# A change to a kernel

A Trainium2 kernel in raw Bass. Each change is traced through the code before it is run; then its result is given, and at the end why.

## The inputs

From the reference program:

~~~python
kernel_name = 'mk_metaformer_d2_conv_nchw256_r4_e4d76e'
~~~

The reference program's inputs, by name, type and shape:

~~~text
x: float32 [8, 64, 24, 24]
L0_conv_w11: float32 [32, 64]
L0_conv_g1: float32 [32]
L0_conv_b1: float32 [32]
L0_conv_m1: float32 [32]
L0_conv_v1: float32 [32]
L0_conv_w12: float32 [64, 496]
L0_conv_g2: float32 [64]
L0_conv_b2: float32 [64]
L0_conv_m2: float32 [64]
L0_conv_v2: float32 [64]
L0_conv_wfc: float32 [64, 128]
L0_conv_bfc: float32 [64]
L0_ffn_Wr: float32 [64, 8]
L0_ffn_br: float32 [8]
L0_ffn_W1: float32 [8, 64, 128]
L0_ffn_b1: float32 [8, 128]
L0_ffn_W2: float32 [8, 128, 64]
L0_ffn_b2: float32 [8, 64]
L0_ffn_gamma: float32 [64]
L0_ffn_beta: float32 [64]
L1_conv_w: float32 [64, 64, 3, 3]
L1_ffn_Wg: float32 [64, 8]
L1_ffn_bg: float32 [8]
L1_ffn_W1: float32 [8, 64, 256]
L1_ffn_b1: float32 [8, 256]
L1_ffn_W2: float32 [8, 256, 64]
L1_ffn_b2: float32 [8, 64]
~~~

## The kernel

This version passes the check below. Parts that the changes do not touch are left out, as marked.

~~~python
from contextlib import ExitStack
import numpy as np
import concourse.bass as bass
from concourse import mybir
BATCH, CH, HT, WD = 8, 64, 24, 24
PIX = HT * WD
MID = 32
EXP = 8
F0 = 128
F1 = 256
HID = F1 // 128
PAIRS = BATCH // 2
COLS = PAIRS * PIX
BANK = 384
TILE = 128
# ... lines 16 to 18 left out
GROUPS = 2
GCH = NCH // GROUPS
GCOLS = COLS // GROUPS
GTILES = NT // GROUPS
GN = 2 * GTILES
PIECES = 4
PIECE = BANK // PIECES
STATS = 3
STAT = BANK // STATS
HALFPIX = PIX // 2
# ... lines 29 to 33 left out
CAPACITY = -(-BATCH * PIX * 5 // (4 * EXP))
# ... lines 35 to 38 left out
F32 = mybir.dt.float32
# ... lines 40 to 42 left out
ACT = mybir.ActivationFunctionType
AX = mybir.AxisListType.X
EARLY = {
    "center": 128, "piece_mean": STATS * 32, "bn1": 4, "bn2": 4, "bfc": 1, "stat_low": 1, "stat_rows": STATS * 128, "w11": 128,
    "l1_sum": 4 * 32, "w12": GT * CH, "half_rows": 4 * 128, "wfcy": 128, "wfcx": 128, "ident": 128,
# ... lines 48 to 55 stand in the diff
    "w1": EXP * F1, "w2": UNITS * CH,
}
def places(table):
    out, at = {}, 0
    for name, n in table.items():
# ... lines 61 to 63 left out
def chunk(c):
    return slice(c * BANK, (c + 1) * BANK)
# ... lines 66 to 75 left out
def pieces(c):
    out, a = [], c * BANK
    while a < (c + 1) * BANK:
        p, y0 = a // PIX, a % PIX // WD
        ny = min(HT - y0, ((c + 1) * BANK - a) // WD)
# ... lines 81 to 87 stand in the diff
SPANS = [(0, 512), (512, 512), (1024, 512), (1536, 512), (2048, 256)]
STEPS = len(SPANS) * TEAMS * BLOCKS
RING = 2
HELD = 4
BOTH_FROM = 7
# ... lines 93 to 97 left out
AMP_BANK = [2, 3]
Y_BANK = [4, 0]
FC_BANK = [5, 1]
# ... lines 101 to 103 left out
CONV_PAIR = [1, 2, 3, 3]
LOGIT_BANK = [5, 6]
TURN_BANK = [6, 7]
# ... lines 107 to 125 left out
ORDER = {
    "PE": """
        unread 9, center 0 0, center 0 1, root 0 0, center 0 2, center 0 3, spread 0 0, root 0 1, amplify 0, center 0 4, center 0 5, spread 0 1, spread 0 2,
        l1 0, root 0 2, amplify 1, turned 0, spread 0 3, spread 0 4, spread 0 5, turned 1, turned 2, l1 1, products 0 0, products 0 1, amplify 2, turned 3,
        l1 2, products 0 2, products 0 3, spread_l1 0, spread_l1 1, products 1 0, amplify 3, products 1 1, products 1 2, products 1 3, products 2 0, l1 3,
# ... lines 131 to 138 stand in the diff
        spread 3 5, mix 1, conv 2, mix 2, conv 3, mix 4, center 4 3, center 4 4, mix 2, center 4 5, mix 4, root 4 1, mix 6, spread 4 3, spread 4 4,
        mix 4, spread 4 5, mix 2, logits 1 0, logits 1 1, logits 1 2, mix 8, turn_all 1, mix 118,
    """,
    "ACT": """
# ... lines 143 to 149 stand in the diff
        moments 4 5, mix 10, gate 1 2, mix 60,
    """,
    "DVE": """
        constants, root 0 0, spread 0 0, root 0 1, spread 0 1, spread 0 2, l1 0, root 0 2, shifted 0, shifted 1, shifted 2, shifted 3, spread 0 3, spread 0 4,
        l1 1, shifted 4, shifted 5, spread 0 5, shifted 6, shifted 7, l1_split 0, shifted 8, shifted 9, l1_split 1, spread_l1 0, l1 2, shifted 10, shifted 11, shifted 12, shifted 13,
        shifted 14, shifted 15, shifted 16, shifted 17, shifted 18, shifted 19, shifted 20, l1 3, shifted 21, shifted 22, shifted 23, spread_l1 1, shifted 24,
        shifted 25, fc 0, l1_split 2, fc 1, l1_split 3, l1 4, shifted 26, shifted 27, shifted 28, shifted 29, shifted 30, shifted 31, shifted 32, spread_l1 2, spread_l1 3, shifted 33,
        shifted 34, shifted 35, shifted 36, shifted 37, fc 2, shifted 38, shifted 39, shifted 40, l1 5, shifted 41, shifted 42, shifted 43, shifted 44, l1_split 4,
        shifted 45, shifted 46, l1_split 5, shifted 47, root 1 0, fc 3, spread_l1 4, spread 1 0, spread_l1 5, spread 1 1, spread 1 2, fc 4, fc 5, center_w2, root 1 1, root 1 2,
        spread 1 3, spread 1 4, spread 1 5, router, down0 0 1, down0 1 1, root 2 0, spread 2 0, spread 2 1, spread 2 2, down0 2 1, down0 3 1, root 3 0, spread 3 0, spread 3 1, spread 3 2, root 2 1, conv 0, spread 2 3,
        spread 2 4, conv 1, spread 2 5, root 4 0, spread 4 0, spread 4 1, spread 4 2, root 3 1, gate 0 0, gate 0 1, gate 0 2, gate 0 3, turn_all 0,
        spread 3 3, spread 3 4, spread 3 5, conv 2, mix 1, conv 3, mix 1, root 4 1, mix 1, spread 4 3, spread 4 4, spread 4 5, mix 1, gate 1 0, gate 1 1,
        gate 1 2, gate 1 3, mix 1, turn_all 1, mix 15,
# ... lines 163 to 177 left out
def build(nc, x, early_in, mix0_in, late_in, gates_hbm, out):
# ... lines 179 to 182 left out
    with ctx:
        def sb(name, shape, dt=F32):
            return ctx.enter_context(nc.sbuf_tensor(name, shape, dt))
        def sem(name):
            return ctx.enter_context(nc.semaphore(name))
# ... lines 188 to 190 left out
        def E(name, rows=128):
            return early[0:rows, at_e[name][0]:at_e[name][1]]
        def M(name, rows=128):
            return mix0[0:rows, at_m[name][0]:at_m[name][1]]
        def L(name, rows=128):
            return late[0:rows, at_l[name][0]:at_l[name][1]]
        X = sb("X", [128, COLS])
        D = sb("D", [128, COLS])
        Q = sb("Q", [128, COLS])
        N = sb("N", [128, COLS])
# ... lines 201 to 204 left out
        rows = sb("rows", [32 * GCH, 6 + GROUPS, STAT], F32R)
# ... lines 206 to 209 left out
        unread = sb("unread", [128, 1])
# ... lines 211 to 221 left out
        w1sel = sb("w1sel", [128, PAIRS, 2, F0])
        h0 = amp_flat[:, 0:COLS].rearrange("p (s n) -> p s n", s=4)
        tmp = [D[:, 0:512], D[:, 512:1024]]
        w2sum = sb("w2sum", [128, EXP + 1])
        imsum = sb("imsum", [128, 2, PAIRS])
        msum = sb("msum", [128, 2, BATCH])
        r8 = sb("r8", [8, 16, 8])
        pick = sb("pick", [8, 2, 8])
        pickv = sb("pickv", [8, 4])
# ... lines 231 to 242 stand in the diff
                                    for q in range(5))
        gmx = sb("gmx", [128, 3, GN])
        apart = sb("apart", [128, 4, GN])
        gw_flat = yraw[:, 3 * GN * EXP:5 * GN * EXP]
        gT = yraw[0:96, 5 * GN * EXP:5 * GN * EXP + GCOLS // 3].rearrange("p (q n) -> p q n", q=3)
# ... lines 248 to 250 left out
        PS = ctx.enter_context(nc.psum_tensor("PS", [128, 8, 512], F32))
        def pair(k, n=BANK, lo=0, hi=128):
            return PS[lo:hi, 2 * k:2 * k + 2, 0:n]
        def psum(bank):
            return PS[:, bank, 0:BANK]
# ... lines 256 to 261 left out
        x_in = [sem(f"x_in{i}") for i in range(PAIRS)]
        first_ld, rows_ld, early_ld, mix0_ld, late_ld = sem("first_ld"), sem("rows_ld"), sem("early_ld"), sem("mix0_ld"), sem("late_ld")
        filled, still, second_x = sem("filled"), sem("still"), sem("second_x")
        bn_a, bn_b = sem("bn_a"), sem("bn_b")
        fold = sem("fold")
        epsset = sem("epsset")
        root = sem("root")
        rows_zero, sel_zero, sel_done = sem("rows_zero"), sem("sel_zero"), sem("sel_done")
        LN = [{k: sem(f"ln{i}_{k}") for k in
               ("centered", "squared", "copied", "summed", "rooted", "inverted", "spread", "normed")}
              for i in range(5)]
        amp_mm, amp_done = sem("amp_mm"), sem("amp_done")
        moved_in = [sem(f"moved_in{i}") for i in range(SLOTS)]
        moved_sw = [sem(f"moved_sw{i}") for i in range(SLOTS)]
        l1_mm, l1_max, l1_inv, l1_sq, l1_bc = sem("l1_mm"), sem("l1_max"), sem("l1_inv"), sem("l1_sq"), sem("l1_bc")
        l1_high, l1_rows, half_done = sem("l1_high"), sem("l1_rows"), sem("half_done")
        turned_mm, gram_done, y_mm, y_copied = sem("turned_mm"), sem("gram_done"), sem("y_mm"), sem("y_copied")
# ... lines 279 to 286 stand in the diff
        conv_mm, x3_done = sem("conv_mm"), sem("x3_done")
        lg_mm, gt, gt_act = sem("lg_mm"), sem("gt"), sem("gt_act")
        gT_mm, gT_done = sem("gT_mm"), sem("gT_done")
        gates_out = [sem(f"gates_out{g}") for g in range(GROUPS)]
        gB_in = [[sem(f"gB_in{q}_{k}") for k in range(len(GATE_LOADS[q]))] for q in range(len(SPANS))]
        f1_mm, f1_act = sem("f1_mm"), sem("f1_act")
        f1_out, o_mul, o_add = sem("f1_out"), sem("o_mul"), sem("o_add")
        stored = sem("stored")
# ... lines 295 to 306 left out
        def shift_group(queue, landed, c, t, parts):
            n = GT * c + t
            queue.wait_ge(amp_done, 2 * c + 2)
            if n >= SLOTS:
                queue.wait_ge(gram_done, 2 * (n - SLOTS) + 2)
            for s in parts:
# ... lines 313 to 318 stand in the diff
            sp.dma_start(X[0:64, 0:PIX], xv[0, 0]).then_inc(x_in[0], 16)
            sp.dma_start(early[:, 0:at_e["stat_rows"][0]], early_in[:, 0:at_e["stat_rows"][0]]).then_inc(first_ld, 16)
            sp.dma_start(early[:, at_e["stat_rows"][0]:at_e["l1_sum"][0]], early_in[:, at_e["stat_rows"][0]:at_e["l1_sum"][0]]).then_inc(rows_ld, 16)
            for p in range(2, PAIRS):
                sp.dma_start(X[0:64, p * PIX:(p + 1) * PIX], xv[p, 0]).then_inc(x_in[p], 16)
            sp.dma_start(early[:, at_e["l1_sum"][0]:], early_in[:, at_e["l1_sum"][0]:]).then_inc(early_ld, 16)
            sp.dma_start(mix0[:, :], mix0_in).then_inc(mix0_ld, 16)
# ... lines 326 to 354 left out
            sp.wait_ge(f0_mm, 4 * PAIRS)
# ... lines 356 to 366 left out
        def _(pe):
            spare = [(4, filled, 1)]
            def center(i, c):
# ... lines 370 to 387 left out
                else:
# ... lines 389 to 391 left out
                    if i == 4:
                        pe.wait_ge(x3_done, images_for(c))
                        if g == 1:
                            pe.wait_ge(x3_done, PAIRS)
                    if k < 2 and i > 2:
                        pe.wait_ge(LN[i - 1]["normed"], GCH * g + k + 2)
                    if (i, c) == (3, 2):
                        pe.wait_ge(f0_act, 4 * PAIRS)
# ... lines 400 to 403 left out
            def unread(n):
# ... lines 405 to 409 left out
            def warm(n, conv_read=0):
# ... lines 411 to 417 left out
            def root_(i, b):
# ... lines 419 to 421 left out
                if i == 2:
                    pe.wait_ge(f0_act, (10, 4 * PAIRS)[b])
# ... lines 424 to 427 left out
                for k in range(STATS):
                    for j, c in enumerate(cs):
                        a = c * BANK + k * STAT
                        mm = pe.matmul(PS[32 * j:32 * j + 32, bank, BANK:BANK + STAT], mean[:, k], Q[:, a:a + STAT],
                                       start=k == 0, stop=k == STATS - 1, skip_group_check=True)
                mm.then_inc(LN[i]["summed"], 1)
            def spread(i, c):
# ... lines 435 to 449 left out
                for k in range(STATS):
                    mm = pe.matmul(PS[:, ln_bank(i, c), k * STAT:(k + 1) * STAT], stat_sel[:, cs.index(c), k],
                                   rows[:, ROWS_AT[i] + b, :], start=True, stop=True, skip_group_check=True)
                mm.then_inc(LN[i]["spread"], 1)
# ... lines 454 to 462 left out
            def l1(c):
# ... lines 464 to 466 left out
                for half in range(2):
                    for k in range(PIECES):
                        mm = pe.matmul(PS[32 * k:32 * k + 32, AMP_BANK[0], BANK:BANK + PIECE], w[:, half], amp[:, c, half, k * PIECE:(k + 1) * PIECE],
                                       start=half == 0, stop=half == 1, skip_group_check=True)
                mm.then_inc(l1_mm, 1)
# ... lines 472 to 482 left out
            def products(c, t):
# ... lines 484 to 489 left out
                for half in range(2):
                    mm = pe.matmul(PS[64 * half:64 * half + 64, Y_BANK[c % 2], 0:BANK], w, gram[:, 2 * (t % 2) + half, :],
                                   start=t == 0, stop=t == GT - 1, skip_group_check=True)
                mm.then_inc(y_mm, 1)
                if t == GT - 1 and Y_BANK[c % 2] == spare[-1][0]:
                    spare.append((4, y_copied, c + 1))
            def spread_l1(c):
# ... lines 497 to 504 left out
                for k in range(PIECES):
                    mm = pe.matmul(PS[:, FC_BANK[c % 2], k * PIECE:(k + 1) * PIECE], half_sel[:, k], rl1rows[:, c % 2, :], start=True, stop=True,
                                   skip_group_check=True)
                mm.then_inc(l1_bc, 1)
            def fc(c):
# ... lines 510 to 512 left out
            def route_logits():
                pe.wait_ge(mix0_ld, 16)
                pe.wait_ge(rt, RT_SUM)
                for a in range(2):
                    mm = pe.matmul(PS[0:8, 4, 0:8], msum[:, a, :], M("wr"), start=a == 0, stop=a == 1)
                mm.then_inc(rt_pe, 1)
            def route_loads():
                pe.wait_ge(rt, RT_SOFT1)
                pe.matmul(PS[0:8, 4, 8:16], M("ones8", 8)[:, 0:8], r8[:, 4, :], start=True, stop=True).then_inc(rt_pe, 1)
            def route_picks():
# ... lines 523 to 547 stand in the diff
                    pe.wait_ge(f0_act, same[-1] + 1)
                if n < 8:
                    pe.wait_ge(LN[1]["normed"], NCH)
                for j in range(2):
                    a = p * PIX + j * HALFPIX
                    for half in range(2):
                        q = slice(64 * half, 64 * half + 64)
                        mm = pe.matmul(PS[:, 2 * hidden0_pair(n + half) + j, 0:HALFPIX], w1sel[q, p, k, :], N[q, a:a + HALFPIX],
                                       start=True, stop=True)
                        if j == 1:
                            mm.then_inc(f0_mm, 1)
                if n == 0:
# ... lines 560 to 569 stand in the diff
                    for half in range(2):
                        mm = pe.matmul(PS[64 * half:64 * half + 64, 4 + j, 0:HALFPIX], w2sel[:, PAIRS * half + p, k, :],
                                       h0[:, 2 * k + half, j * HALFPIX:(j + 1) * HALFPIX], start=k == 0, stop=k == 1,
                                       skip_group_check=True)
                mm.then_inc(f0_out, 1)
                if k == 1:
                    spare.append((4, f0_res, p + 1))
            def conv(p):
                pe.wait_ge(late_ld, 16)
                pe.wait_ge(LN[3]["normed"], chunks_for(p))
                if p == 0:
                    pe.wait_ge(f0_act, 4 * PAIRS)
                elif p == 1:
                    pe.wait_ge(f0_res, PAIRS)
# ... lines 584 to 589 left out
                for tap in range(TAPS):
                    dy, dx = tap // 3, tap % 3
                    for half in range(2):
                        q = slice(64 * half, 64 * half + 64)
                        for j in range(2):
                            o = 64 * (half ^ j)
                            mm = pe.matmul(PS[o:o + 64, 2 * CONV_PAIR[p] + j, 0:HALFPIX], w[q, tap, :],
                                           iv[q, j * ROWS + dy:j * ROWS + dy + ROWS, dx:dx + WD],
                                           start=tap == 0, stop=tap == TAPS - 1, skip_group_check=True)
                mm.then_inc(conv_mm, 1)
                if CONV_PAIR[p] == 2:
                    spare.append((4, x3_done, p + 1))
            def logits(g, k):
                pe.wait_ge(late_ld, 16)
                pe.wait_ge(x3_done, PAIRS // GROUPS * (g + 1))
                pe.wait_ge(LN[4]["normed"], GCH * (g + 1) if g else k + 1)
                for t in tiles(GCH * g + k):
                    n = 2 * (t - GTILES * g)
                    mm = pe.matmul(PS[:, LOGIT_BANK[g], EXP * n:EXP * (n + 2)], N[:, t * TILE:(t + 1) * TILE], L("wg"), start=True, stop=True)
                if k == GCH - 1:
                    mm.then_inc(lg_mm, 1)
            def turn_all(g):
# ... lines 612 to 616 left out
                for t in range(GTILES):
                    mm = pe.matmul(PS[32 * (t % 3):32 * (t % 3) + 32, TURN_BANK[g], t // 3 * TILE:(t // 3 + 1) * TILE],
                                   gw_flat[:, 2 * EXP * t:2 * EXP * (t + 2)], E("ident"), start=True, stop=True, skip_group_check=True)
                mm.then_inc(gT_mm, 3)
            def hidden(q, g, b):
# ... lines 622 to 625 left out
                if n < RING:
                    pe.wait_ge(x3_done, PAIRS // GROUPS)
# ... lines 628 to 631 left out
                for half in range(2):
                    rows = slice(64 * half, 64 * half + 64)
                    for r in range(TEAM):
                        u = (TEAM * g + r) * F1 + 64 * b
                        mm = pe.matmul(PS[64 * r:64 * r + 64, 2 * ring(n) + half, 0:w], L("w1")[rows, u:u + 64], N[rows, a:a + w],
                                       start=True, stop=True, skip_group_check=True)
                mm.then_inc(f1_mm, 1)
            def down(q, g, b):
# ... lines 640 to 643 left out
                if b == 0:
# ... lines 645 to 647 left out
                    elif m == 0:
                        pe.wait_ge(x3_done, PAIRS // GROUPS)
# ... lines 650 to 653 left out
                u = (BLOCKS * g + b) * CH
                for r in range(TEAM):
                    rows = slice(64 * r, 64 * r + 64)
                    for half in range(2):
                        mm = pe.matmul(PS[64 * half:64 * half + 64, down_bank(m) + r, 0:w], L("w2")[rows, u:u + CH],
                                       hid(n, half)[rows, 0:w], start=b == 0, stop=b == BLOCKS - 1, skip_group_check=True)
# ... lines 660 to 666 stand in the diff
                if name in part:
                    part[name](*at)
        @block.scalar
        def _(act):
            def load_table(function):
                act.activation(unread[:, :], eps[:, 0:1], function)
            def constants():
                for p in range(PAIRS):
# ... lines 675 to 678 left out
                act.activation(bnw[:, 0:1], E("bn1")[:, 3:4], ACT.Sqrt, bias=eps[:, 1:2]).then_inc(bn_a, 1)
                act.activation(bnw[:, 4:5], E("bn2")[:, 3:4], ACT.Sqrt, bias=eps[:, 1:2]).then_inc(bn_a, 1)
# ... lines 681 to 690 left out
            def copy(i, c):
                act.wait_ge(LN[i]["centered"], c + 1)
                act.activation(cols(D, c), psum(ln_bank(i, c)), ACT.Copy).then_inc(LN[i]["copied"], 1)
            def root_(i, b):
# ... lines 695 to 697 left out
                act.activation(roots[0:n, ROWS_AT[i] + b, :], PS[0:n, sums_bank(i, b), BANK:BANK + STAT], ACT.Sqrt,
                               bias=eps[0:n, e:e + 1]).then_inc(LN[i]["rooted"], 1)
# ... lines 700 to 703 left out
            def amplify(c):
                act.wait_ge(fold, 2)
                for half in range(2):
                    act.wait_ge(amp_mm, 2 * c + half + 1)
                    act.activation(amp[:, c, half, :], psum(AMP_BANK[half]), ACT.Relu, bias=bnw[:, 3:4],
                                   scale=bnw[:, 2:3]).then_inc(amp_done, 1)
            def l1(c):
# ... lines 711 to 715 left out
                act.activation(rl1high[:, :], rl1sq[:, c % 2, :], ACT.Copy, scale=E("stat_low")).then_inc(l1_high, 1)
            def products(c, t):
                if t == GT - 1:
                    act.wait_ge(y_mm, GT * (c + 1))
                    act.activation(cols(yraw, c), psum(Y_BANK[c % 2]), ACT.Copy).then_inc(y_copied, 1)
            def fc(c):
                act.wait_ge(y_scaled, c + 1)
                act.activation(cols(yraw, c), cols(yraw, c), ACT.Relu, bias=bnw[:, 7:8], scale=bnw[:, 6:7]).then_inc(y_act, 1)
            def router():
                act.wait_ge(rt, RT_L1)
                act.activation(r8[:, 3, :], r8[:, 0, :], ACT.Exp, bias=r8[:, 1, 0:1], accum_out=r8[:, 2, 0:1]).then_inc(rt_act, 1)
                act.wait_ge(rt, RT_L2)
                act.activation(r8[:, 7, :], r8[:, 6, :], ACT.Exp, accum_out=r8[:, 2, 1:2]).then_inc(rt_act, 1)
# ... lines 729 to 761 stand in the diff
                    act.activation(apart[:, 1, :], apart[:, 0, :], ACT.Tanh, scale=0.5).then_inc(gt_act, 1)
            def hidden(q, g, b):
                n = (TEAMS * q + g) * BLOCKS + b
                w = SPANS[q][1]
                act.wait_ge(late_ld, 16)
                if n < HELD:
                    act.wait_ge(f0_out, 2 * PAIRS)
                else:
                    act.wait_ge(f1_out, n - HELD + 1)
                act.wait_ge(f1_mm, n + 1)
                act.activation(h2[n // 2 % 2][:, 2 * (n % 2):2 * (n % 2) + 2, 0:w], pair(ring(n), w), ACT.Gelu,
# ... lines 773 to 779 stand in the diff
                    part[name](*at)
            a, n = SPANS[-1]
            act.wait_ge(o_add, EXP * len(SPANS))
            act.dma_start(ov[1][:, PAIRS - 1, a - (PAIRS - 1) * PIX:], X[64:128, a:a + n]).then_inc(stored, 16)
        @block.gpsimd
        def _(pool):
# ... lines 786 to 791 left out
            for j in range(GCH):
                one = slice(32 * j, 32 * j + 32)
# ... lines 794 to 801 left out
                        pool.wait_ge(moved_in[behind % SLOTS], landed_by(behind))
                    if (c, t) == (1, GT - 1):
                        pool.wait_ge(still, 1)
                    shift_group(pool, moved_sw, c, t, (2, 3))
# ... lines 806 to 831 stand in the diff
            ve.memset(eps[:, 1:2], 1e-5).then_inc(epsset, 1)
            ve.memset(fill[:, :], 0.0).then_inc(filled, 1)
            ve.memset(rows[:, :, :].bitcast(F32), 0.0).then_inc(rows_zero, 1)
            ve.wait_ge(rows_zero, 1)
            last = moved[MID * 3:MID * 4, :, :, :].rearrange("p (r t) h n -> p t r (h n)", t=GT)
            ve.memset(last[:, GT - 1], 0.0).then_inc(still, 1)
            step = {}
            def then(ins, s=rt):
                ins.then_inc(s, 1)
                step[s.name] = step.get(s.name, 0) + 1
                ve.wait_ge(s, step[s.name])
            def constants():
                ve.wait_ge(first_ld, 16)
                ve.wait_ge(bn_a, 2)
                for k, name in enumerate(("bn1", "bn2")):
# ... lines 847 to 850 left out
                    ve.tensor_tensor(bnw[:, o + 2:o + 3], bnw[:, o + 1:o + 2], g, ALU.mult).then_inc(bn_b, 1)
                    ve.wait_ge(bn_b, 3 * k + 2)
                    ve.tensor_tensor(bnw[:, o + 1:o + 2], bnw[:, o + 2:o + 3], m, ALU.mult).then_inc(bn_b, 1)
# ... lines 854 to 877 left out
            def high_and_low(i, b, n, y):
                then(ve.tensor_scalar(high[0:n], y, E("stat_low")[0:n], None, ALU.mult), root)
                ve.tensor_tensor(rows[0:n, ROWS_AT[i] + b, :], y, high[0:n].bitcast(F32), ALU.subtract).then_inc(LN[i]["inverted"], 1)
            def spread(i, c):
                ve.wait_ge(LN[i]["spread"], c + 1)
                if i == 2:
                    ve.wait_ge(f0_res, images_for(c))
                    ve.scalar_tensor_tensor(out=cols(N, c), in0=psum(ln_bank(i, c)), scalar=M("gamma"), in1=cols(D, c),
                                            op0=ALU.mult, op1=ALU.mult).then_inc(LN[2]["normed"], 1)
                    ve.wait_ge(LN[2]["normed"], c + 1)
                    ve.scalar_tensor_tensor(out=cols(X, c), in0=cols(N, c), scalar=M("beta"), in1=cols(X, c),
                                            op0=ALU.add, op1=ALU.add).then_inc(x2_done, 1)
# ... lines 890 to 907 left out
                else:
                    ve.tensor_tensor(cols(N, c), psum(ln_bank(i, c)), cols(D, c), ALU.mult).then_inc(LN[i]["normed"], 1)
            def l1(c):
# ... lines 911 to 915 left out
                ve.tensor_scalar(rl1[:, :], PS[0:32 * PIECES, AMP_BANK[0], BANK:BANK + PIECE], 1e-12, None, ALU.max).then_inc(l1_max, 1)
# ... lines 917 to 924 left out
            def shifted(n):
# ... lines 926 to 937 left out
                ve.tensor_tensor(gram[:, 2 * (t % 2) + half, :], src, amp[:, c, half, :],
                                 ALU.mult).then_inc(gram_done, 1)
            def spread_l1(c):
                ve.wait_ge(y_copied, c + 1)
                ve.wait_ge(l1_bc, c + 1)
                ve.tensor_tensor(cols(yraw, c), psum(FC_BANK[c % 2]), cols(yraw, c), ALU.mult).then_inc(y_scaled, 1)
            def fc(c):
                ve.wait_ge(fc_mm, c + 1)
                ve.scalar_tensor_tensor(out=cols(X, c), in0=psum(FC_BANK[c % 2]), scalar=E("bfc"), in1=cols(X, c),
# ... lines 947 to 958 stand in the diff
                ve.wait_ge(mix0_ld, 16)
                ve.wait_ge(LN[1]["normed"], NCH)
                each = [128, 2, 2, PAIRS]
                then(ve.tensor_tensor(msum[:, :, :].rearrange("p a (h b) -> p a h b", h=2), imsum[:, :, :].unsqueeze(2).to_broadcast(each),
                                      M("half").rearrange("p (h b) -> p h b", h=2).unsqueeze(1).to_broadcast(each), ALU.mult))
                assert step[rt.name] == RT_SUM
                ve.wait_ge(rt_pe, 1)
                then(ve.scalar_tensor_tensor(out=r8[:, 0, :], in0=PS[0:8, 4, 0:8], scalar=1.0 / PIX, in1=M("br", 8),
                                             op0=ALU.mult, op1=ALU.add))
                then(ve.tensor_reduce(r8[:, 1, 0:1], r8[:, 0, :], AX, ALU.max, negate=True))
                assert step[rt.name] == RT_L1
                ve.wait_ge(rt_act, 1)
                then(ve.reciprocal(r8[:, 1, 1:2], r8[:, 2, 0:1]))
                then(ve.tensor_scalar(r8[:, 4, :], r8[:, 3, :], r8[:, 1, 1:2], None, ALU.mult))
                assert step[rt.name] == RT_SOFT1
                ve.wait_ge(rt_pe, 2)
                then(ve.reciprocal(r8[:, 10, :], PS[0:8, 4, 8:16]))
                then(ve.tensor_scalar(r8[:, 10, :], r8[:, 10, :], CAPACITY / PIX, 1.0, ALU.mult, ALU.min))
                then(ve.tensor_tensor(r8[:, 5, :], r8[:, 4, :], r8[:, 10, :], ALU.mult))
                then(ve.max(best8[:, :], r8[:, 5, :]))
# ... lines 979 to 1026 stand in the diff
                    ve.scalar_tensor_tensor(out=icols(D, p), in0=pair(2, HALFPIX), scalar=b2sel[:, p:p + 1],
                                            in1=icols(N, p), op0=ALU.add, op1=ALU.add).then_inc(f0_res, 1)
            def conv(p):
                ve.wait_ge(conv_mm, p + 1)
                for j in range(2):
                    a = p * PIX + j * HALFPIX
                    for lo, hi in ([(0, 128)], [(0, 64), (64, 128)])[j]:
                        o = 64 * j - lo if j else 0
                        last = ve.scalar_tensor_tensor(out=X[lo:hi, a:a + HALFPIX], in0=PS[o:o + hi - lo, 2 * CONV_PAIR[p] + j, 0:HALFPIX],
                                                       scalar=1.0 / TAPS, in1=X[lo:hi, a:a + HALFPIX], op0=ALU.mult, op1=ALU.add)
                last.then_inc(x3_done, 1)
            def gate(g, k):
                wide = [128, GN, EXP]
                order = L("order").unsqueeze(1).to_broadcast(wide)
# ... lines 1041 to 1075 left out
            def turn_all(g):
# ... lines 1077 to 1079 left out
                ve.tensor_copy(gT[:, :, :], PS[0:96, TURN_BANK[g], 0:3 * TILE].rearrange("p (q n) -> p q n", q=3)).then_inc(gT_done, 3)
            def down(q, g, b):
# ... lines 1082 to 1091 left out
                for r in range(TEAM):
                    e = TEAM * g + r
                    ve.scalar_tensor_tensor(out=tmp[r][:, 0:w], in0=PS[:, down_bank(m) + r, 0:w], scalar=L("b2")[:, e:e + 1],
                                            in1=gB[q % 2][:, e, 0:w], op0=ALU.add, op1=ALU.mult).then_inc(o_mul, 1)
                for r in range(TEAM):
# ... lines 1097 to 1099 left out
                    ve.tensor_tensor(X[:, a:a + w], tmp[r][:, 0:w], X[:, a:a + w], ALU.add).then_inc(o_add, 1)
# ... lines 1101 to 1107 left out
    return np.concatenate([a, a], axis=0)
def column(v):
    return np.reshape(v, (-1, 1))
# ... lines 1111 to 1137 left out
def packed(v):
# ... lines 1139 to 1141 left out
        for half in range(2):
# ... lines 1143 to 1148 left out
        for half in range(2):
# ... lines 1150 to 1157 left out
    diag = np.zeros((8, BATCH, 2), np.float32)
    diag[np.arange(8), np.arange(8)] = 1
    early = pack(EARLY, {
        "center": blockdiag(np.eye(CH, dtype=np.float32) - np.float32(1 / CH)),
        "piece_mean": np.reshape(piece_mean, (128, -1)),
        "stat_rows": np.reshape(stat_rows, (128, -1)),
        "stat_low": np.reshape(np.repeat([[0, 1]] * 4, 16), (128, 1)).astype(np.float32),
        "ident": np.eye(128, dtype=np.float32),
        "turned": turned,
        "w11": halves(np.concatenate([v["L0_conv_w11"].T] * 4, axis=1)),
        "bn1": np.concatenate([np.stack([v[f"L0_conv_{q}1"] for q in "gbmv"], axis=1)] * 4, axis=0),
        "bn2": halves(np.stack([v[f"L0_conv_{q}2"] for q in "gbmv"], axis=1)),
        "bfc": halves(column(v["L0_conv_bfc"])),
        "l1_sum": np.reshape(l1_sum, (128, -1)),
        "half_rows": np.reshape(half_rows, (128, -1)),
        "w12": gram_weights(v["L0_conv_w12"]),
        "wfcy": blockdiag(v["L0_conv_wfc"][:, 0:CH].T),
        "wfcx": blockdiag(v["L0_conv_wfc"][:, CH:2 * CH].T),
    })
# ... lines 1177 to 1184 stand in the diff
        "b2": v["L0_ffn_b2"],
# ... lines 1186 to 1192 stand in the diff
        "wg": np.reshape(wg, (128, -1)),
        "bg": np.stack([v["L1_ffn_bg"]] * 128),
        "order": np.stack([EXP - np.arange(EXP, dtype=np.float32)] * 128),
        "b1": v["L1_ffn_b1"].reshape(TEAMS, TEAM, BLOCKS, 64).transpose(1, 3, 0, 2).reshape(128, -1),
        "b2": halves(v["L1_ffn_b2"].T),
        "w1": halves(v["L1_ffn_W1"].transpose(1, 0, 2)),
        "w2": v["L1_ffn_W2"].reshape(TEAMS, TEAM, BLOCKS, 64, CH).transpose(1, 3, 0, 2, 4).reshape(128, -1),
    })
    return early, mix0, late
def kernel(**inputs):
    import concourse.bacc as bacc
    from concourse.bass_utils import run_bass_kernel_spmd
    v = {name: np.asarray(a) for name, a in inputs.items()}
    early, mix0, late = packed(v)
    arrays = {"x_in": np.ascontiguousarray(v["x"]), "early_in": early, "mix0_in": mix0, "late_in": late}
# ... lines 1208 to 1213 left out
~~~

## The check

Each version is built for the chip and then run in the instruction-level simulator with its race detector on. The run must end, and the outputs must be finite and agree with the reference within bounds. A version can fail by a data race, a semaphore race, a deadlock, NaN or inf, wrong values, a read of memory that it has not written, or a refusal by the build. The simulator fills memory that was never written with NaN and refuses most reads of bytes that still belong to an earlier tile.

## Change 1, to the kernel above

~~~diff
--- before.py
+++ after.py
@@ -48,8 +48,8 @@
     "turned": GT * 128,
 }
 MIX0 = {
-    "wr": EXP, "br": EXP, "iota": EXP, "eye8": 8, "diag": 16, "half": BATCH,
-    "ones8": 128, "b2": CH, "gamma": 1, "beta": 1, "w1": EXP * F0, "w2b1": EXP * (CH + 1),
+    "wr": EXP, "br": EXP, "mine": 1, "diag": 16, "half": BATCH,
+    "ones8": 128, "b2": CH, "gamma": 1, "beta": 1, "b1": F0, "w1": EXP * F0, "w2": EXP * CH,
 }
 LATE = {
     "conv": TAPS * CH, "wg": 2 * EXP, "bg": EXP, "order": EXP, "b1": UNITS, "b2": EXP,
@@ -81,7 +81,8 @@
         out.append((p, y0, ny))
         a += ny * WD
     return out
-RT_SUM, RT_L1, RT_SOFT1, RT_PICKED, RT_L2, RT_IDX, RT_DIFF, RT_WD, RT_WB, RT_WDT, RT_B2 = 1, 3, 5, 11, 12, 13, 15, 21, 22, 23, 24
+RT_SUM, RT_L1, RT_SOFT1, RT_PICKED, RT_L2, RT_IDX, RT_HOT, RT_DIFF, RT_B1, RT_WD, RT_WB, RT_WDT, RT_B2 = 1, 3, 5, 11, 12, 13, 14, 16, 17, 20, 21, 23, 24
+B1_AT, WEIGHT_AT, B2_AT = 400, 416, 432
 GT_LOGITS, GT_APART, GT_ALL = 1, 9, 18
 GATE_PIECES = 4
 FAR = 3e38
@@ -131,8 +132,8 @@
         products 2 1, amplify 4, products 2 2, fc 0, fc 1, spread_l1 2, spread_l1 3, l1 4, products 2 3, products 3 0, amplify 5, products 3 1, products 3 2,
         products 3 3, center 1 0, center 1 1, fc 2, products 4 0, l1 5, products 4 1, products 4 2, center 1 2, products 4 3, fc 3, products 5 0, products 5 1,
         root 1 0, products 5 2, products 5 3, spread_l1 4, spread 1 0, spread_l1 5, spread 1 1, spread 1 2, fc 4, fc 5, center 1 3, center 1 4, center 1 5,
-        root 1 1, root 1 2, warm 2, spread 1 3, spread 1 4, unread 3, spread 1 5, warm 2, route_logits, warm 2, route_loads, warm 2, route_picks, warm 4,
-        hidden0 0, weights, unread 5, hidden0 2, bias, down0 0 0, hidden0 4, down0 0 1, hidden0 6, down0 1 0, hidden0 8, down0 1 1, hidden0 10, root 2 0, down0 2 0, hidden0 12, down0 2 1, spread 2 0, spread 2 1, hidden0 14, spread 2 2,
+        root 1 1, root 1 2, warm 2, spread 1 3, spread 1 4, unread 3, spread 1 5, warm 2, route_logits, warm 2, route_loads, warm 2, route_picks, warm 2, first_bias, warm 1,
+        hidden0 0, weights, hidden0 2, bias, down0 0 0, hidden0 4, down0 0 1, hidden0 6, down0 1 0, hidden0 8, down0 1 1, hidden0 10, root 2 0, down0 2 0, hidden0 12, down0 2 1, spread 2 0, spread 2 1, hidden0 14, spread 2 2,
         center 3 0, center 3 1, center 3 2, down0 3 0, down0 3 1, root 3 0, unread 3, root 2 1, spread 3 0, spread 3 1, spread 3 2, conv 0,
         spread 2 3, spread 2 4, conv 1, center 4 0, spread 2 5, center 3 3, center 4 1, center 4 2, center 3 4, root 4 0, center 3 5, unread 3, root 3 1,
         spread 4 0, spread 4 1, warm 2 1, spread 4 2, mix 1, logits 0 0, logits 0 1, mix 1, logits 0 2, mix 7, turn_all 0, spread 3 3, spread 3 4,
@@ -143,7 +144,7 @@
         constants, moments 0 0, root 0 0, moments 0 1, moments 0 2, moments 0 3, root 0 1, amplify 0, moments 0 4, moments 0 5, root 0 2, amplify 1, amplify 2,
         l1 0, l1 1, products 0 3, amplify 3, products 1 3, fc 0, fc 1, amplify 4, l1 2, l1 3, products 2 3, amplify 5, products 3 3, fc 2, fc 3, moments 1 0,
         moments 1 1, moments 1 2, l1 4, l1 5, root 1 0, products 4 3, products 5 3, fc 4, fc 5, moments 1 3, moments 1 4, moments 1 5, root 1 1, root 1 2,
-        router, select 0, hidden0 0, select_scaled 0, hidden0 1, hidden0 2, hidden0 3, select 1, hidden0 4, hidden0 5, select_scaled 1, hidden0 6, hidden0 7,
+        router, hidden0 0, hidden0 1, hidden0 2, hidden0 3, hidden0 4, hidden0 5, hidden0 6, hidden0 7,
         hidden0 8, hidden0 9, moments 2 0, moments 2 1, moments 2 2, hidden0 10, hidden0 11, hidden0 12, hidden0 13, hidden0 14, hidden0 15, table 0,
         moments 3 0, square 3 1, square 3 2, copy 3 1, copy 3 2, moments 2 3, root 3 0, moments 2 4, moments 2 5, root 2 1, moments 4 0, square 3 3,
         moments 4 1, square 4 2, copy 4 2, copy 3 3, root 4 0, moments 3 4, moments 3 5, root 3 1, table 1, mix 3, gate 0 2, mix 7, moments 4 3, moments 4 4,
@@ -231,12 +232,13 @@
         pickd = sb("pickd", [8, 2, BATCH, 2])
         pickb = sb("pickb", [128, BATCH * 2])
         picki = sb("picki", [1, BATCH * 2], I32)
+        hot = sb("hot", [8, 2, BATCH * 2])
+        b1sel = sb("b1sel", [128, BATCH * 2])
         best8 = sb("best8", [8, EXP])
         expert8 = sb("expert8", [8, EXP], mybir.dt.uint32)
         wdT = sb("wdT", [8, 8])
         b2sel = sb("b2sel", [128, PAIRS])
         w2sel = sb("w2sel", [128, BATCH, 2, CH])
-        w2b1sel = sb("w2b1sel", [128, 4 * PAIRS, CH + 1])
         img = sb("img", [128, PAIRS, PADN])
         gB_odd = sb("gB_odd", [128, EXP * 512])
         lg, key, gcmp, gw, pick1 = (yraw[:, q * GN * EXP:(q + 1) * GN * EXP].rearrange("p (n e) -> p n e", e=EXP)
@@ -279,8 +281,7 @@
         y_scaled, y_act, fc_mm, x1_done = sem("y_scaled"), sem("y_act"), sem("fc_mm"), sem("x1_done")
         rt, rt_pe, rt_act = sem("rt"), sem("rt_pe"), sem("rt_act")
         w2_less = sem("w2_less")
-        sel_w1, sel_w1p, sel_w2, sel_b1 = sem("sel_w1"), sem("sel_w1p"), sem("sel_w2"), sem("sel_b1")
-        sel_w2p, sel_b1p = sem("sel_w2p"), sem("sel_b1p")
+        sel_w1, sel_w2 = sem("sel_w1"), sem("sel_w2")
         f0_mm, f0_act, f0_out, f0_res = sem("f0_mm"), sem("f0_act"), sem("f0_out"), sem("f0_res")
         x2_done = sem("x2_done")
         img0 = sem("img0")
@@ -313,6 +314,11 @@
                 d = shift_of(t, s)
                 rows = MID // 2 if d == MID // 2 else MID
                 queue.dma_start(moved[MID * s:MID * s + rows, n % SLOTS, :, :], amp[64 * (s // 2) + d:64 * (s // 2) + d + rows, c, :, :]).then_inc(landed[n % SLOTS], 16)
+        def chosen(engine):
+            out = []
+            for n in range(0, 2 * BATCH, 4):
+                out += nc.values_load_multi_w_load_instructions(picki[0:1, n:n + 4], engines=(engine,), min_val=0, max_val=EXP - 1)[1]
+            return out
         block = ctx.enter_context(nc.Block())
         @block.sync
         def _(sp):
@@ -523,25 +529,25 @@
                 pe.wait_ge(rt, RT_PICKED)
                 pe.matmul(PS[:, 4, 16:32], M("ones8", 8), pickd[:, 0, :, :].rearrange("p b c -> p (b c)"),
                           start=True, stop=True).then_inc(rt_pe, 1)
+            def first_bias():
+                pe.wait_ge(rt, RT_HOT)
+                pe.matmul(PS[:, 5, B1_AT:B1_AT + 2 * BATCH], M("b1", 8), hot[:, 0, :], start=True, stop=True, skip_group_check=True).then_inc(rt_pe, 1)
             def weights():
                 pe.wait_ge(rt, RT_WD)
-                pe.matmul(PS[:, 5, 32:48], M("ones8", 8), pickd[:, 1, :, :].rearrange("p b c -> p (b c)"),
-                          start=True, stop=True)
-                pe.matmul(PS[0:8, 5, 0:8], r8[:, 14, :], M("eye8", 8), start=True, stop=True,
-                          skip_group_check=True).then_inc(rt_pe, 1)
+                pe.matmul(PS[:, 5, WEIGHT_AT:WEIGHT_AT + 2 * BATCH], M("ones8", 8), pickd[:, 1, :, :].rearrange("p b c -> p (b c)"),
+                          start=True, stop=True, skip_group_check=True).then_inc(rt_pe, 1)
             def bias():
                 pe.wait_ge(rt, RT_WDT)
                 pe.wait_ge(w2_less, 4)
                 for half in range(2):
-                    mm = pe.matmul(PS[64 * half:64 * half + 64, 5, 16:16 + PAIRS], M("b2", 8), wdT[:, PAIRS * half:PAIRS * half + PAIRS],
+                    mm = pe.matmul(PS[64 * half:64 * half + 64, 5, B2_AT:B2_AT + PAIRS], M("b2", 8), wdT[:, PAIRS * half:PAIRS * half + PAIRS],
                                    start=True, stop=True, skip_group_check=True)
                 mm.then_inc(rt_pe, 1)
             def hidden0(n):
                 p, k = n // 4, n // 2 % 2
                 if n % 2:
                     return
-                pe.wait_ge(sel_w1, 2 * p + k + 1)
-                pe.wait_ge(sel_w1p, 2 * p + k + 1)
+                pe.wait_ge(sel_w1, 2 * (2 * p + k) + 2)
                 pe.wait_ge(LN[1]["normed"], chunks_for(p))
                 same = [m for m in range(n) for half in range(2) if hidden0_pair(m) == hidden0_pair(n + half)]
                 if same:
@@ -560,10 +566,10 @@
                     spare.append((4, rt, RT_IDX))
             def down0(p, k):
                 pe.wait_ge(f0_act, 4 * p + 2 * k + 2)
-                pe.wait_ge((sel_w2, sel_w2p)[p // 2], 2 * (2 * (p % 2) + 1) + k + 1)
+                pe.wait_ge(sel_w2, 2 * (2 * p + k) + 2)
                 if k == 0:
                     if p == 0:
-                        pe.wait_ge(rt, RT_B2)
+                        pe.wait_ge(rt, RT_HOT)
                     else:
                         pe.wait_ge(f0_res, p)
                 for j in range(2):
@@ -660,7 +666,7 @@
                 mm.then_inc(f1_out, 1)
             part = {"center": center, "root": root_, "spread": spread, "amplify": amplify, "l1": l1, "turned": turned,
                     "products": products, "spread_l1": spread_l1, "fc": fc, "route_logits": route_logits, "route_loads": route_loads,
-                    "route_picks": route_picks, "weights": weights, "bias": bias, "unread": unread, "warm": warm, "hidden0": hidden0,
+                    "route_picks": route_picks, "first_bias": first_bias, "weights": weights, "bias": bias, "unread": unread, "warm": warm, "hidden0": hidden0,
                     "down0": down0, "conv": conv, "logits": logits, "turn_all": turn_all, "hidden": hidden,
                     "down": down}
             for name, *at in order("PE"):
@@ -729,33 +735,15 @@
                 load_table(ACT.Gelu)
                 act.wait_ge(rt, RT_DIFF)
                 act.activation(r8[:, 12, 1:2], r8[:, 12, 0:1], ACT.Tanh, scale=0.5).then_inc(rt_act, 1)
-            def select(p):
-                act.wait_ge(rt, RT_IDX)
-                act.wait_ge(w2_less, 4)
-                w2b1 = M("w2b1").rearrange("p (e n) -> p e n", e=EXP)
-                for half in range(2):
-                    b = PAIRS * half + p
-                    for k in range(2):
-                        n = 2 * (2 * p + half) + k
-                        e = act.value_load(picki[0:1, 2 * b + k:2 * b + k + 1], min_val=0, max_val=EXP - 1)
-                        act.activation(w2b1sel[:, n, :], w2b1[:, bass.ds(e, 1), :], ACT.Copy).then_inc(sel_b1, 1)
-            def select_scaled(p):
-                for half in range(2):
-                    b = PAIRS * half + p
-                    for k in range(2):
-                        n = 2 * (2 * p + half) + k
-                        act.wait_ge(sel_b1, n + 1)
-                        act.wait_ge(rt, RT_WB)
-                        wk = pickb[:, 2 * b + k:2 * b + k + 1]
-                        act.activation(w2sel[:, b, k, :], w2b1sel[:, n, 0:CH], ACT.Copy, scale=wk).then_inc(sel_w2, 1)
             def hidden0(n):
                 p, k, half = n // 4, n // 2 % 2, n % 2
                 act.wait_ge(f0_mm, n + 1)
-                act.wait_ge((sel_b1, sel_b1p)[p // 2], 2 * (2 * (p % 2) + half) + k + 1)
+                act.wait_ge(rt, RT_B1)
                 if n >= 4:
                     act.wait_ge(f0_out, 2 * (p - 1) + k + 1)
+                n_of = 2 * (PAIRS * half + p) + k
                 act.activation(two(h0[:, 2 * k + half, :]), pair(hidden0_pair(n), HALFPIX), ACT.Gelu,
-                               bias=w2b1sel[:, 2 * (2 * p + half) + k, CH:CH + 1]).then_inc(f0_act, 1)
+                               bias=b1sel[:, n_of:n_of + 1]).then_inc(f0_act, 1)
             def gate(g, k):
                 if k == 2:
                     act.wait_ge(gt, GT_ALL * g + GT_APART)
@@ -773,7 +761,7 @@
                                bias=L("b1")[:, BLOCKS * g + b:BLOCKS * g + b + 1]).then_inc(f1_act, 1)
             part = {"constants": constants, "moments": moments, "square": square, "copy": copy, "root": root_, "table": table,
                     "amplify": amplify, "l1": l1,
-                    "products": products, "fc": fc, "router": router, "select": select, "select_scaled": select_scaled, "hidden0": hidden0, "gate": gate,
+                    "products": products, "fc": fc, "router": router, "hidden0": hidden0, "gate": gate,
                     "hidden": hidden}
             for name, *at in order("ACT"):
                 if name in part:
@@ -806,26 +794,14 @@
             pool.wait_ge(img0, 1)
             pool.wait_ge(mix0_ld, 16)
             pool.wait_ge(rt, RT_IDX)
+            w1 = M("w1").rearrange("p (e f) -> p e f", e=EXP)
+            experts = chosen(mybir.EngineType.Pool)
             for p in range(PAIRS):
-                b = PAIRS + p
-                w1 = M("w1").rearrange("p (e f) -> p e f", e=EXP)
                 for k in range(2):
-                    e = pool.value_load(picki[0:1, 2 * b + k:2 * b + k + 1], min_val=0, max_val=EXP - 1)
-                    pool.tensor_copy(w1sel[64:128, p, k, :], w1[64:128, bass.ds(e, 1), :]).then_inc(sel_w1p, 1)
-            pool.wait_ge(sel_w1p, 2 * PAIRS)
-            pool.wait_ge(w2_less, 4)
-            w2b1 = M("w2b1").rearrange("p (e n) -> p e n", e=EXP)
-            for p in range(PAIRS // 2, PAIRS):
-                for half in range(2):
-                    b = PAIRS * half + p
-                    for k in range(2):
-                        n = 2 * (2 * (p - PAIRS // 2) + half) + k
-                        e = pool.value_load(picki[0:1, 2 * b + k:2 * b + k + 1], min_val=0, max_val=EXP - 1)
-                        pool.tensor_copy(w2b1sel[:, 2 * PAIRS + n, :], w2b1[:, bass.ds(e, 1), :]).then_inc(sel_b1p, 1)
-                        pool.wait_ge(sel_b1p, n + 1)
-                        pool.wait_ge(rt, RT_WB)
-                        wk = pickb[:, 2 * b + k:2 * b + k + 1]
-                        pool.tensor_scalar(w2sel[:, b, k, :], w2b1sel[:, 2 * PAIRS + n, 0:CH], wk, None, ALU.mult).then_inc(sel_w2p, 1)
+                    for half in range(2):
+                        rows = slice(64 * half, 64 * half + 64)
+                        e = experts[2 * (2 * p + k) + half]
+                        pool.tensor_copy(w1sel[rows, p, k, :], w1[rows, bass.ds(e, 1), :]).then_inc(sel_w1, 1)
         @block.vector
         def _(ve):
             ve.memset(eps[:, 0:1], 1e-6)
@@ -947,12 +923,12 @@
                                         op0=ALU.add, op1=ALU.add).then_inc(x1_done, 1)
             def center_w2():
                 ve.wait_ge(mix0_ld, 16)
-                w2b1 = M("w2b1").rearrange("p (e n) -> p e n", e=EXP)
-                ve.tensor_reduce(w2sum[:, 0:EXP], w2b1[:, :, 0:CH], AX, ALU.add).then_inc(w2_less, 1)
+                w2 = M("w2").rearrange("p (e n) -> p e n", e=EXP)
+                ve.tensor_reduce(w2sum[:, 0:EXP], w2, AX, ALU.add).then_inc(w2_less, 1)
                 ve.tensor_reduce(w2sum[0:8, EXP:EXP + 1], M("b2", 8), AX, ALU.add).then_inc(w2_less, 1)
                 ve.wait_ge(w2_less, 2)
-                ve.scalar_tensor_tensor(out=w2b1[:, :, 0:CH], in0=w2sum[:, 0:EXP].unsqueeze(2).to_broadcast([128, EXP, CH]), scalar=-1.0 / CH,
-                                        in1=w2b1[:, :, 0:CH], op0=ALU.mult, op1=ALU.add).then_inc(w2_less, 1)
+                ve.scalar_tensor_tensor(out=w2, in0=w2sum[:, 0:EXP].unsqueeze(2).to_broadcast([128, EXP, CH]), scalar=-1.0 / CH,
+                                        in1=w2, op0=ALU.mult, op1=ALU.add).then_inc(w2_less, 1)
                 ve.scalar_tensor_tensor(out=M("b2", 8), in0=w2sum[0:8, EXP:EXP + 1].to_broadcast([8, CH]), scalar=-1.0 / CH,
                                         in1=M("b2", 8), op0=ALU.mult, op1=ALU.add).then_inc(w2_less, 1)
             def router():
@@ -979,48 +955,50 @@
                 then(ve.max_index(expert8[:, :], best8[:, :], r8[:, 5, :]))
                 diag = M("diag", 8).rearrange("p (b k) -> p b k", b=BATCH)
                 wide = [8, BATCH, 2]
-                expert = r8[:, 13, 0:2]
                 weight = pickv[:, 2:4]
                 then(ve.tensor_tensor(pickd[:, 0, :, :], diag, expert8[:, 0:2].unsqueeze(1).to_broadcast(wide), ALU.mult))
                 assert step[rt.name] == RT_PICKED
                 then(ve.tensor_scalar(r8[:, 6, :], best8[:, :], best8[:, 0:1], None, ALU.subtract))
                 assert step[rt.name] == RT_L2
                 ve.wait_ge(rt_pe, 3)
-                then(ve.tensor_copy(picki[:, :], PS[0:1, 4, 16:32]))
+                then(ve.tensor_copy(picki[:, :].rearrange("p (b k h) -> p h b k", b=PAIRS, k=2),
+                                    PS[0:1, 4, 16:32].rearrange("p (h b k) -> p h b k", h=2, k=2)))
                 assert step[rt.name] == RT_IDX
+                then(ve.tensor_scalar(hot[:, 0, :], PS[0:8, 4, 16:32], M("mine", 8), None, ALU.is_equal))
+                assert step[rt.name] == RT_HOT
                 ve.wait_ge(rt_act, 2)
                 then(ve.reciprocal(r8[:, 1, 2:3], r8[:, 2, 1:2]))
                 then(ve.tensor_scalar(r8[:, 12, 0:1], r8[:, 7, 1:2], r8[:, 7, 0:1], r8[:, 1, 2:3], ALU.subtract, ALU.mult))
                 assert step[rt.name] == RT_DIFF
-                then(ve.tensor_copy(expert, expert8[:, 0:2]))
-                pick_w1(0, 0)
+                ve.wait_ge(rt_pe, 4)
+                then(ve.tensor_copy(b1sel[:, :], PS[:, 5, B1_AT:B1_AT + 2 * BATCH]))
+                assert step[rt.name] == RT_B1
+                experts = chosen(mybir.EngineType.DVE)
                 ve.wait_ge(rt_act, 3)
                 for k in range(2):
                     then(ve.tensor_scalar(pickv[:, 2 + k:3 + k], r8[:, 12, 1:2], (-0.5, 0.5)[k], 0.5, ALU.mult, ALU.add))
-                then(ve.tensor_scalar(r8[:, 15, :], M("iota", 8), expert[:, 0:1], weight[:, 0:1], ALU.is_equal, ALU.mult))
-                then(ve.tensor_scalar(r8[:, 14, :], M("iota", 8), expert[:, 1:2], weight[:, 1:2], ALU.is_equal, ALU.mult))
-                ve.tensor_tensor(pickd[:, 1, :, :], diag, weight.unsqueeze(1).to_broadcast(wide), ALU.mult)
-                then(ve.tensor_tensor(r8[:, 14, :], r8[:, 14, :], r8[:, 15, :], ALU.add))
+                then(ve.tensor_tensor(pickd[:, 1, :, :], diag, weight.unsqueeze(1).to_broadcast(wide), ALU.mult))
                 assert step[rt.name] == RT_WD
-                pick_w1(0, 1)
-                ve.wait_ge(rt_pe, 4)
-                then(ve.tensor_copy(pickb[:, :], PS[:, 5, 32:48]))
+                ve.wait_ge(rt_pe, 5)
+                then(ve.tensor_copy(pickb[:, :], PS[:, 5, WEIGHT_AT:WEIGHT_AT + 2 * BATCH]))
                 assert step[rt.name] == RT_WB
-                then(ve.tensor_copy(wdT[:, :], PS[0:8, 5, 0:8]))
+                pick_w2(experts, 0)
+                then(ve.tensor_tensor(hot[:, 1, :], hot[:, 0, :], pickb[0:8, :], ALU.mult))
+                then(ve.tensor_reduce(wdT[:, :], hot[:, 1, :].rearrange("p (b k) -> p b k", k=2), AX, ALU.add))
                 assert step[rt.name] == RT_WDT
-                pick_w1(1, 0)
-                pick_w1(1, 1)
-                ve.wait_ge(rt_pe, 5)
-                then(ve.tensor_copy(b2sel[:, :], PS[:, 5, 16:16 + PAIRS]))
+                pick_w2(experts, 1)
+                ve.wait_ge(rt_pe, 6)
+                then(ve.tensor_copy(b2sel[:, :], PS[:, 5, B2_AT:B2_AT + PAIRS]))
                 assert step[rt.name] == RT_B2
-                for b in range(2, PAIRS):
-                    for k in range(2):
-                        pick_w1(b, k)
-            def pick_w1(b, k):
-                w1 = M("w1").rearrange("p (e f) -> p e f", e=EXP)
-                ve.wait_ge(mix0_ld, 16)
-                e = ve.value_load(picki[0:1, 2 * b + k:2 * b + k + 1], min_val=0, max_val=EXP - 1)
-                ve.tensor_copy(w1sel[0:64, b, k, :], w1[0:64, bass.ds(e, 1), :]).then_inc(sel_w1, 1)
+                for p in range(2, PAIRS):
+                    pick_w2(experts, p)
+            def pick_w2(experts, p):
+                w2 = M("w2").rearrange("p (e n) -> p e n", e=EXP)
+                for k in range(2):
+                    for half in range(2):
+                        b = PAIRS * half + p
+                        e = experts[2 * (2 * p + k) + half]
+                        ve.tensor_scalar(w2sel[:, b, k, :], w2[:, bass.ds(e, 1), :], pickb[:, 2 * b + k:2 * b + k + 1], None, ALU.mult).then_inc(sel_w2, 1)
             def down0(p, k):
                 if k == 1:
                     ve.wait_ge(f0_out, 2 * p + 2)
@@ -1177,8 +1155,7 @@
     mix0 = pack(MIX0, {
         "wr": halves(v["L0_ffn_Wr"]),
         "br": np.stack([v["L0_ffn_br"]] * 8),
-        "iota": np.stack([np.arange(EXP, dtype=np.float32)] * 8),
-        "eye8": np.eye(8, dtype=np.float32),
+        "mine": column(np.arange(EXP, dtype=np.float32)),
         "diag": diag,
         "half": np.repeat(np.eye(2, dtype=np.float32), 64, axis=0).repeat(PAIRS, axis=1),
         "ones8": np.ones((8, 128), np.float32),
@@ -1186,7 +1163,8 @@
         "gamma": halves(column(v["L0_ffn_gamma"])),
         "beta": halves(column(v["L0_ffn_beta"])),
         "w1": halves(v["L0_ffn_W1"].transpose(1, 0, 2)),
-        "w2b1": np.concatenate([v["L0_ffn_W2"].transpose(1, 0, 2), v["L0_ffn_b1"].T[:, :, None]], axis=2),
+        "b1": v["L0_ffn_b1"],
+        "w2": v["L0_ffn_W2"].transpose(1, 0, 2),
     })
     late = pack(LATE, {
         "conv": halves(v["L1_conv_w"].reshape(CH, CH, TAPS).transpose(1, 2, 0)),
~~~

### Trace

1. Hunks in order.
 - MIX0: `iota` and `eye8` go, `mine` 1 and `b1` 128 come, `w2b1` becomes `w2`.
 - RT constants: RT_HOT and RT_B1 added; columns B1_AT 400, WEIGHT_AT 416, B2_AT 432.
 - PE order: `first_bias` and warms added, `unread 5` removed. ACT order: selects removed.
 - Buffers: `hot`, `b1sel` in, `w2b1sel` out. Semaphores: sel_w1p, sel_b1, sel_b1p, sel_w2p out.
 - `chosen` loads 16 experts per engine.
 - PE: first_bias, weights and bias write bank 5 at 400, 416, 432; hidden0 and down0 waits change.
 - ACT: hidden0 takes its bias from `b1sel`. Pool: all w1sel copies. DVE: center_w2 on `w2`, new router tail, pick_w2. Host packing follows.

2. Do the rt constants match the `then` calls? msum 1; logits 2, max 3 (L1); reciprocal 4, product 5 (SOFT1); 6, 7, 8, max 9, max_index 10, pickd 11 (PICKED); 12 (L2); picki 13 (IDX); hot 14 (HOT); 15, 16 (DIFF); b1sel 17 (B1); two pickv 18, 19; pickd 20 (WD); pickb 21 (WB); hot product 22; wdT 23 (WDT); b2sel 24 (B2). Every assert agrees. rt_pe runs logits 1, loads 2, picks 3, first_bias 4, weights 5, bias 6, as the DVE waits expect.

3. Expert order. picki is viewed as `(b k h)`, so its place is 2*(2p+k)+half; the source is `(h b k)`, 8*half+2p+k. First: p=0,k=0,half=1 takes source 8, image 4, choice 0, stored at 1. Last: p=3,k=1,half=1 takes 15, stored at 15. Both pick_w2 and Pool index `2 * (2 * p + k) + half`. Correct.

4. b1sel. Lhs b1 is [8,128], rhs hot[:,0,:] is [8,16], output [128,16], column 2*image+k. ACT reads `n_of = 2 * (PAIRS * half + p) + k`. hot compares partition e with `mine` = e, exact integers. DVE may read PSUM, with one PSUM tensor input and a pointer scalar in SBUF. wdT sums hot*weight over k, giving [expert, image], what the b2 matmul needs.

5. sel counts. Pool increments sel_w1 twice per (p,k): first wait 2, middle (2,0) 10, last (3,1) 16. pick_w2 increments twice per (p,k) too, and down0 waits the same numbers. All sixteen are produced, by one engine each, in that order.

6. Removed waits. ACT and Pool held `w2_less` 4; pick_w2 on DVE has none. Is the centred w2 finished when read? It is written in center_w2, and the DVE then waits on many increments of later instructions of its own strictly FIFO queue. The old pickd write without an increment, published by the following instruction's RT_WD, used the same completion order. The wait on RT_WB at 21 covers w2. Bias still has `pe.wait_ge(w2_less, 4)`. h0's first write is after RT_B1, later than the former RT_IDX.

7. Deadlock? PE first_bias needs HOT, which needs rt_pe 3. DVE B1 needs rt_pe 4, already issuable. hidden0 0 needs Pool only, after IDX. weights needs WD, needing rt_act 3 from ACT's router after DIFF. bias needs WDT, which waits on nothing from PE after weights. b2sel needs rt_pe 6. No cycle.

8. Space: w2b1sel frees 4160 bytes; mix0 grows 105 words, 420 bytes; hot and b1sel add 192. It shrinks. The multi-load builder call and its register use are not printed; nothing visible refuses it. The `[128,1,64]` input against `[128,64]` output has the shape pairing that the tensor_copy had.

9. Bank 5. first_bias writes 400:416 after HOT; the DVE's earlier bank 5 reads precede the router. weights writes after WD 20, past b1sel's read at 17. bias writes after WDT 23, past pickb's read at 21. Bank 5 is thus handed over properly so far. The warm and hidden0_pair banks are left out.

10. What follows bias on PE? `down0 0 0`, which writes `PS[..., 4 + j, 0:HALFPIX]`, j=1 being bank 5, columns 0:288, all four quadrants. The old wait was RT_B2, i.e. after the b2sel copy. The new one is `pe.wait_ge(rt, RT_HOT)`, value 14. Its other waits: f0_act 2 (ACT, needing only RT_B1 and f0_mm) and sel_w2 2, met inside pick_w2(experts, 0), before WDT.

11. Is the DVE's `tensor_copy(b2sel, PS[:, 5, B2_AT:B2_AT + PAIRS])` ordered against it? DVE does pick_w2(experts, 1), then waits rt_pe 6, then reads bank 5 columns 432:436 on 128 partitions. PE, after bias, needs none of that to start down0 0 0. Neither side waits for the other. The bytes are disjoint, but the Trainium skill's PSUM page says that a TensorE write and a VectorE read of one bank and quadrant collide even at disjoint columns, and that the guard must go by bank and quadrant, not address. The four small DVE instructions of pick_w2(1) delay the copy into the time of the down0 matmuls, so overlap is plausible and not just formal.

12. Does another line close it? The `f0_res` wait applies only for p > 0. RT_HOT protects bank 4 alone, whose last read is `hot`. In contrast, `root_` for i=2, writing only columns 384:512, waits on f0_act, consistent with bank-level care (the bank map is left out). No printed line closes step 11.

13. Weighing: indices, counts and values hold. The unordered pair found is PE down0(0,0), j=1, against the DVE b2sel copy on bank 5. The forecast is a PSUM bank conflict reported as a data race. The doubt is whether the detector judges by bank or by byte; by bytes alone the version would pass.

Verdict before the run: it fails with a data race (chance of passing: 42 in 100).

### Result

The version failed with a data race.

~~~text
PsumBankConflict: PSUM bank conflict (core 0): DVE READ(PS) and the earlier PE WRITE(PS) both use PSUM bank 5, partitions 0-31, and nothing orders them: the earlier instruction is PE instruction #278 and engine DVE is only synchronized with PE instructions through #275.
Prior Instruction I-687 :  PE Matmult out=[dt.float32@PS_set+2560:[[4096, 64], [1, 288]]] in=[dt.float32@amp_set+288:[[4608, 128], [1, 288]], dt.float32@w2sel_set:[[1024, 128], [1, 64]]] start_tensor_calc=True stop_tensor_calc=False tile_size=(128, 64) tile_position=(0, 0) 
Current Instruction I-3902 : DVE TensorCopy wait:S[rt_pe]>=6 out=[dt.float32@b2sel_set:[[4, 128], [1, 4]]] in=[dt.float32@PS_set+2992:[[4096, 128], [1, 4]]]  update:S[rt]++1
~~~

## Trying a fix

Steps 10 and 11 found it: offset 2560 is bank 5, written by `down0(0, 0)` with j=1; 2992 is column 432, `B2_AT`, read by I-3902 after `rt_pe` 6. The `RT_HOT` wait must cover that copy, so it becomes `RT_B2`.

~~~diff
--- before.py
+++ after.py
@@ -570,5 +570,5 @@
                 if k == 0:
                     if p == 0:
-                        pe.wait_ge(rt, RT_HOT)
+                        pe.wait_ge(rt, RT_B2)
                     else:
                         pe.wait_ge(f0_res, p)
~~~

With `RT_B2` at 24, PE starts `down0 0 0` only after the b2sel copy, the last printed DVE read of bank 5 in the router. No cycle appears: `bias` precedes `down0` on PE, and `pick_w2(experts, 1)` waits on no engine. Later pairs wait on `f0_res`. The remaining risk is a fault hidden behind this one, in the left-out bank maps, in SP lines or in wrong values; it seems small. Chance of passing: 88 in 100.

The patched version passed the check.

The run confirms the cause and the wait on `RT_B2`; the patched version was not run on a chip. The patch cures the fault by putting back one removed line, with more order than needed: the j=0 matmuls of `down0 0 0` write only bank 4, and now lose their possible overlap with the `b2sel` copy. The wait could stand before the j=1 matmuls alone.

## Why change 1 failed

The rule is that a PSUM write has to be ordered after the earlier accesses, reads and writes alike, that other engines make to each bank and quadrant it writes. Before the change `pe.wait_ge(rt, RT_B2)` did so for both banks of `down0`; RT_HOT does so for bank 4 alone.

A chip is harmed if the accesses overlap in time: the Trainium skill's PSUM page says that a TensorE write and a VectorE read in one bank and quadrant raise an error.

The trace in hindsight. The forecast was right, and by the right cause. Steps 10 and 11 decided it, and they hold. The result settles the doubt in step 13: the detector judges by bank and partitions. The patched version passed, so the check found nothing against the hidden0_pair banks that step 9 left open, or against the multi-load call of step 8.

Two details are inexact, without effect on the forecast. Step 1 says "warms added", but `warm 4` was replaced by `warm 2` and `warm 1` around `first_bias`. Step 7 says "hidden0 0 needs Pool only", but it also waits on `LN[1]["normed"]`, which the DVE's `router` has already waited for.

To carry over. When a wait before a PSUM write is loosened to an earlier count, check that every earlier access by another engine to each bank and quadrant that the instructions behind the wait write is still ordered before them, by this wait or by another, and not only for the bank for which the new count was chosen.
